# A change to a kernel

A Trainium2 kernel in raw Bass. Each change is traced through the code before it is run; then its result is given, and at the end why.

## The inputs

From the reference program:

~~~python
kernel_name = 'mk_gnn_preln_d2_gnn_r8_310ea3'
~~~

The reference program's inputs, by name, type and shape:

~~~text
x: float32 [6250, 64]
src: int32 [206250]
dst: int32 [206250]
L0_gnn_W1: float32 [64, 128]
L0_gnn_b1: float32 [128]
L0_gnn_W2: float32 [128, 128]
L0_gnn_b2: float32 [128]
L0_gnn_W3: float32 [128, 128]
L0_gnn_b3: float32 [128]
L0_gnn_W4: float32 [128, 64]
L0_gnn_b4: float32 [64]
L1_gnn_WM1: float32 [64, 128]
L1_gnn_bM1: float32 [128]
L1_gnn_WM2: float32 [128, 128]
L1_gnn_bM2: float32 [128]
L1_gnn_WM3: float32 [128, 64]
L1_gnn_bM3: float32 [64]
L1_gnn_WU1: float32 [128, 128]
L1_gnn_bU1: float32 [128]
L1_gnn_WU2: float32 [128, 128]
L1_gnn_bU2: float32 [128]
L1_gnn_WU3: float32 [128, 64]
L1_gnn_bU3: float32 [64]
~~~

## The kernel

This version passes the check below. Parts that the changes do not touch are left out, as marked.

~~~python
import numpy as np
import concourse.bass as bass
from concourse import mybir
from contextlib import ExitStack
FP32 = mybir.dt.float32
BF16 = mybir.dt.bfloat16
I32 = mybir.dt.int32
ALU = mybir.AluOpType
ACT = mybir.ActivationFunctionType
AX = mybir.AxisListType
P = 128
N = 6250
E = 206250
F = 64
H = 128
NW = -(-N // P)
NWP = -(-NW // 4) * 4
NB4 = NWP // 4
NT = -(-E // (P * P))
NCH = -(-E // P)
J = 38
COLS = NT * P + 40
XM = J - 1
# ... lines 24 to 30 stand in the diff
RB = 8192
FAR = 64 * P
SKIP = NT * P
KEPT = 64
assert J * P < RB and NW <= 64
class Phase:
    def __init__(self, nc, tag):
        self.nc, self.tag, self.ctx, self.sems = nc, tag, ExitStack(), []
    def sb(self, name, shape, dt=FP32):
        return self.ctx.enter_context(self.nc.sbuf_tensor(f"{self.tag}_{name}", shape, dt))
    def ps(self, name, shape, dt=FP32):
        return self.ctx.enter_context(self.nc.psum_tensor(f"{self.tag}_{name}", shape, dt))
    def sem(self, name):
        self.sems.append(self.ctx.enter_context(self.nc.semaphore(f"{self.tag}_{name}")))
        return self.sems[-1]
# ... lines 46 to 55 left out
def group_pairs(eng, row):
    return eng.value_load(row[0:1, 2 * NW:2 * NW + 1], min_val=NW // 2 - 2, max_val=GMAX // 2 - 2) + 2
def sort_edges(nc, tag, src, dst, dram, row, left):
    with ExitStack() as ctx:
        def sb(name, shape, dt):
            return ctx.enter_context(nc.sbuf_tensor(name, shape, dt))
        key = sb("key", [P, COLS], FP32)
# ... lines 63 to 65 left out
        tri = sb("tri", [P, P], BF16)
        ones = sb("ones", [P, P], BF16)
# ... lines 68 to 71 left out
        minus64w = sb("minus64w", [P, NW], FP32)
        with Phase(nc, "columns") as ph:
            tmp = ph.sb
            srow = tmp("srow", [P, NT, P], I32)
            drow = tmp("drow", [P, NT, P], I32)
            bits = tmp("bits", [P, NT, P], I32)
            hi = tmp("hi", [P, NT, P], I32)
            rows = [tmp(n, [P, NT, P], FP32) for n in ("key_row", "tile_row", "slow_row", "dlow_row")]
            dhi = tmp("dhi", [P, NT, P], FP32)
            dmax = tmp("dmax", [P, NT], FP32)
            dmin = tmp("dmin", [P, NT], FP32)
            cid1 = tmp("cid1", [P, NT], FP32)
            wgrid = tmp("wgrid", [P, NW, NT], FP32)
            hit = tmp("hit", [P, 2, NW, NT], FP32)
# ... lines 86 to 88 left out
            steps = tmp("steps", [NW, NCH // J + 1], FP32)
# ... lines 90 to 99 left out
            step = ph.sem("vector_steps")
# ... lines 101 to 111 left out
            with nc.Block() as block:
# ... lines 113 to 134 left out
                def _(pool):
                    nc.gpsimd.memset(drow[:, NT - 1, :], FAR).then_inc(padded, 1)
                    nc.gpsimd.memset(srow[:, NT - 1, :], 0).then_inc(padded, 1)
# ... lines 138 to 141 left out
                    nc.gpsimd.iota(minus64w[:, :], [[-64, NW]], 0, 0, **kw).then_inc(consts, 1)
                    nc.gpsimd.iota(cid1[:, :], [[P, NT]], 1, 1, **kw).then_inc(consts, 1)
                    nc.gpsimd.iota(wgrid[:, :, :], [[1, NW], [0, NT]], 0, 0, **kw).then_inc(consts, 1)
                    nc.gpsimd.iota(steps[:, :], [[J, NCH // J + 1]], 0, 0, **kw).then_inc(consts, 1)
# ... lines 146 to 149 left out
                    nc.gpsimd.memset(low[:, :, NT * P:COLS], 0.0).then_inc(consts, 1)
                @block.vector
                def _(dve):
                    done = [0]
                    def link(ins):
                        done[0] += 1
                        ins.then_inc(step, 1)
                        dve.wait_ge(step, done[0])
# ... lines 158 to 171 left out
                    link(v.tensor_scalar(hi[:, :, :], drow[:, :, :], 127, None, ALU.bitwise_and))
                    link(v.tensor_scalar(dlow_row[:, :, :], hi[:, :, :], 1.0, None, ALU.add))
                    rows_done = done[0]
                    assert rows_done == ROWS_DONE
                    v.tensor_reduce(dmax[:, :], dhi[:, :, :], AX.X, ALU.max)
                    link(v.tensor_reduce(dmin[:, :], dhi[:, :, :], AX.X, ALU.min))
                    wide = [P, NW, NT]
                    v.tensor_tensor(hit[:, 0, :, :], dmax[:, None, :].broadcast_to(wide), wgrid[:, :, :], ALU.is_ge)
                    link(v.tensor_tensor(hit[:, 1, :, :], dmin[:, None, :].broadcast_to(wide), wgrid[:, :, :], ALU.is_le))
                    link(v.tensor_scalar(dmax[:, :], cid1[:, :], float(-1 - NT * P), None, ALU.add))
                    v.tensor_tensor(hit[:, 0, :, :], hit[:, 0, :, :], dmax[:, None, :].broadcast_to(wide), ALU.mult)
                    link(v.tensor_tensor(hit[:, 1, :, :], hit[:, 1, :, :], cid1[:, None, :].broadcast_to(wide), ALU.mult))
                    v.tensor_reduce(ends[:, 0, :], hit[:, 0, :, :], AX.X, ALU.min)
                    link(v.tensor_reduce(ends[:, 1, :], hit[:, 1, :, :], AX.X, ALU.max))
                    assert done[0] == ENDS_DONE
                    for t in range(NT):
# ... lines 188 to 190 left out
                        v.tensor_copy(key[:, c], b[:, 0, :])
# ... lines 192 to 196 left out
                    link(v.tensor_scalar(span[:, 0:1], span[:, 0:1], float(NT * P), None, ALU.add))
                    link(v.tensor_tensor(span[:, 2:3], span[:, 1:2], span[:, 0:1], ALU.subtract))
                    link(v.tensor_scalar(stepped[:, :], steps[:, :], span[:, 2:3], None, ALU.is_lt))
                    link(v.tensor_reduce(span[:, 3:4], stepped[:, :], AX.X, ALU.add))
# ... lines 201 to 205 left out
                    link(v.tensor_scalar(pairs_i[:, 0:1], pe_tot[0:1, :], -3.0, None, ALU.add))
                    link(v.tensor_scalar(pairs_i[:, 1:2], pairs_i[:, 0:1], 1, None, ALU.logical_shift_right))
                    link(v.tensor_copy(pairs_f[:, 0:1], pairs_i[:, 1:2]))
                    v.tensor_copy(row[:, 2 * NW:2 * NW + 1], pairs_f[:, 0:1])
                    v.tensor_scalar(row[:, 2 * NW + 1:2 * NW + 2], pairs_f[:, 0:1], float(KEPT // 2 - 2), None, ALU.min)
                    v.tensor_scalar(row[:, 2 * NW + 2:2 * NW + 3], pairs_f[:, 0:1], 2.0, 4.0, ALU.mult, ALU.add).then_inc(table_done, 1)
                @block.tensor
                def _(pe):
                    pe.wait_ge(step, ROWS_DONE)
                    for t in range(NT):
                        if t >= 4:
                            pe.wait_ge(copied, t - 3)
                        for k in range(4):
                            last = nc.tensor.transpose(pt[t % 4][:, k, :], rows[k][:, t, :], ident[:, :])
                        last.then_inc(turned, 1)
                    pe.wait_ge(step, ENDS_DONE)
# ... lines 222 to 224 left out
                    nc.tensor.matmul(pe_tot[:, :], onesf[:, :], span[:, 3:4], start=True, stop=True).then_inc(summed, 1)
        ph = ctx.enter_context(Phase(nc, "sort"))
        sb, MAIN = ph.sb, 4 * MAIN_BLOCKS
        def pair(name, shape, dt):
            return [ph.sb(f"{name}{i}", shape, dt) for i in range(2)]
        grid_k = sb("grid_k", [P, P, J], BF16)
        grid_a = sb("grid_a", [P, NW, J], BF16)
        grid_x = sb("grid_x", [P, 3, J], FP32)
        grid_r = sb("grid_r", [P, SLOTS - MAIN], FP32)
        stage_key = sb("stage_key", [P, 2, J], BF16)
# ... lines 235 to 241 stand in the diff
        low_main = pair("low_main", [P, 2, J], BF16)
        low_f = sb("low_f", [P, 2, J])
        resets = sb("resets", [P, NW, J])
        ranks = sb("ranks", [P, NW, J])
        picked = sb("picked", [P, NW, J])
        rank = sb("rank", [P, J])
        fields = sb("fields", [P, 5, J], I32)
        row_of = pair("row_of", [P, J], BF16)
        is_main = sb("is_main", [P, J], BF16)
        is_extra = sb("is_extra", [P, J], BF16)
        xslot = pair("xslot", [P, J], FP32)
        nx_i = sb("nx_i", [P, 2, NW], I32)
        nx = sb("nx", [P, 3, NW])
        nx_end = pair("nx_end", [P, NW], FP32)
        nb_i = sb("nb_i", [P, 2], I32)
        nb_max = sb("nb_max", [P, 1])
        left_f = sb("left_f", [1, 2])
        ones_f = sb("ones_f", [P, NW])
        tile_rb = sb("tile_rb", [P, NW])
# ... lines 261 to 263 left out
        meta = pair("meta", [P, 4], I32)
        sorted_sb = pair("sorted_sb", [P, 2, SLOTS], BF16)
        ps_base = [ph.ps(f"ps_base{i}", [P, NW]) for i in range(2)]
        ps_cnt = [ph.ps(f"ps_cnt{i}", [P, NW]) for i in range(2)]
        ps_rank = ph.ps("ps_rank", [P, 7, J])
        ps_sorted = [ph.ps(f"ps_sorted{i}", [P, 2, SLOTS]) for i in range(2)]
        assert NW % 7 == 0
        sem = ph.sem
        grids = sem("grids_ready")
# ... lines 273 to 286 stand in the diff
        extra_ready = sem("extra_ready")
        main_ready = sem("main_ready")
        placed = sem("placed")
        meta_ready = sem("meta_ready")
        cargoed = sem("cargoed")
        permuted = sem("permuted")
        sorted_out = sem("sorted_copied")
        stored = [sem(f"stored{i}") for i in range(2)]
        rare_stored = [sem(f"rare_stored{i}") for i in range(2)]
        meta_stored = [sem(f"meta_stored{i}") for i in range(2)]
        passed = sem("passed")
        def over_groups(eng, body):
            n = group_pairs(eng, row)
            for b in range(2):
                body(b, b, True)
            with eng.Fori(1, n) as i:
                for b in range(2):
                    body(i * 2 + b, b, False)
# ... lines 305 to 349 stand in the diff
                nc.gpsimd.iota(grid_k[:, :, :], [[1, P], [0, J]], 0, 0, **kw)
                nc.gpsimd.iota(grid_x[:, :, :], [[1, 3], [0, J]], 1, 0, **kw)
                nc.gpsimd.iota(grid_r[:, :], [[1, SLOTS - MAIN]], MAIN - NW + 1, 0, **kw).then_inc(grids, 1)
                for b in range(2):
                    nc.gpsimd.memset(cargo[b][:, :, MAIN:SLOTS, :], 0.0).then_inc(zeroed, 1)
                dirty = [pool.alloc_register(f"pool_dirty{b}") for b in range(2)]
                for b in range(2):
                    pool.reg_mov(dirty[b], 0)
                copies = pool.alloc_register("pool_rare_groups")
                pool.reg_mov(copies, 1)
                def cargo_of(g, b, first):
# ... lines 361 to 366 stand in the diff
                    with pool.If(pool.snap(dirty[b], min_val=0, max_val=1) > 0):
                        nc.gpsimd.memset(cargo[b][:, :, MAIN:SLOTS, :], 0.0).then_inc(zeroed, 1)
                        pool.reg_mov(dirty[b], 0)
                    with pool.If(nb > MAIN_BLOCKS):
                        done = pool.snap(copies, min_val=1, max_val=1 << 20)
                        nc.gpsimd.tensor_copy(low_f[:, :, :], stage_low[:, b, :, :]).then_inc(rare_scalars, 1)
                        pool.wait_ge(rare_scalars, done)
                        pool.sem_inc(passed, 1)
                        for k in range(2):
                            for j in range(J):
                                nc.gpsimd.tensor_scalar(cargo[b][:, k, MAIN:SLOTS, j], grid_r[:, :], xslot[b][:, j:j + 1],
                                                        low_f[:, k, j:j + 1], ALU.is_equal, ALU.mult)
                        pool.reg_mov(dirty[b], 1)
                        pool.reg_add(copies, copies, 1)
                    for k in range(2):
                        last = nc.gpsimd.tensor_tensor(cargo[b][:, k, NW:MAIN, :], extra[b][:, :, :],
# ... lines 383 to 390 stand in the diff
            @block.vector
# ... lines 392 to 397 stand in the diff
                v.memset(ones_f[:, :], 1.0)
                dve.wait_ge(grids, 1)
                v.tensor_scalar(lane_x[:, 1:2], lane_x[:, 0:1], 0.0, None, ALU.is_ge).then_inc(lanes, 1)
                v.tensor_scalar(lane_x[:, 2:3], lane_x[:, 0:1], 0.0, None, ALU.is_lt).then_inc(lanes, 1)
# ... lines 402 to 413 stand in the diff
                                    row_of[b][:, None, :].broadcast_to([P, P, J]), ALU.is_equal).then_inc(placed, 1)
                def copy_out(g, b):
                    dve.wait_ge(permuted, g + 3)
                    dve.wait_ge(stored[b], (g - b) * 8 + 16)
                    dve.wait_ge(rare_stored[b], (g - b) * 8 + 16)
                    v.tensor_copy(sorted_sb[b][:, :, :], ps_sorted[b][:, :, :]).then_inc(sorted_out, 1)
                def ended_before(g, b):
                    v.tensor_scalar(ended[:, :], nx_end[b][:, 0:NW - 1], lane_x[:, 0:1], None, ALU.is_le).then_inc(meta_steps, 1)
                def count_ended(g, b):
                    dve.wait_ge(meta_steps, g * 2 + 1)
                    v.tensor_reduce(ended_n[:, :], ended[:, :], AX.X, ALU.add).then_inc(meta_steps, 1)
# ... lines 425 to 512 stand in the diff
                dve.wait_ge(lanes, 4)
# ... lines 514 to 564 stand in the diff
                n = over_groups(sp, store)
                for b in range(2):
                    sp.wait_ge(stored[b], n * 16 + 16)
                    sp.wait_ge(rare_stored[b], n * 16 + 16)
                    sp.wait_ge(meta_stored[b], n * 16)
                sp.sem_inc(passed, 1)
def known_pairs(eng, row):
    return eng.value_load(row[0:1, 2 * NW + 1:2 * NW + 2], min_val=NW // 2 - 2, max_val=KEPT // 2 - 2) + 2
def over_pairs(eng, row, body):
    n = known_pairs(eng, row)
    for b in range(2):
        body(b, b)
    with eng.Fori(1, n) as i:
        for b in range(2):
            body(i * 2 + b, b)
    return n
def aggregate(nc, tag, dram, row, parts, width, acc, build):
    with Phase(nc, tag) as ph:
        B = MAIN_BLOCKS
# ... lines 584 to 587 left out
        assert (B - 1) % RING == 0
# ... lines 589 to 613 left out
        def at_start(g, upto):
            return isinstance(g, int) and g < upto
# ... lines 616 to 625 left out
        with nc.Block() as block:
            @block.sync
            def _(sp):
                def load(g, b):
                    if not at_start(g, 2):
                        sp.wait_ge(added, g - 1)
                    sp.dma_start(metas[b][:, :, :].rearrange("o p k -> o (p k)"),
                                 dram["meta"][bass.ds(g, 1), :, :].rearrange("o p k -> o (p k)")).then_inc(meta_in[b], 16)
                    if build:
                        sp.dma_start(lists[b][:, :, :].rearrange("p k s -> p (k s)"),
                                     dram["main"][bass.ds(g, 1), :, :].rearrange("o p k -> (o p) k")).then_inc(list_in[b], 16)
# ... lines 637 to 652 left out
            def _(pool):
# ... lines 654 to 656 left out
                def fetch_tiles(g, b):
                    pool.wait_ge(meta_in[b], (g - b) * 8 + 16)
                    pool.sem_inc(meta_seen, 1)
# ... lines 660 to 662 left out
                    for x in range(3):
                        last = nc.gpsimd.tensor_copy(
                            xtiles[b][:, x, :].bitcast(I32),
                            parts[:, bass.ds(a[x], 1), :, :].rearrange("p o t f -> p (o t f)").bitcast(I32))
                    last.then_inc(tiles_ready, 1)
                over_pairs(pool, row, fetch_tiles)
            @block.vector
            def _(dve):
                v = nc.vector
                wreg = dve.alloc_register(f"{tag}_window")
                def load_window(g, b):
                    dve.wait_ge(meta_in[b], (g - b) * 8 + 16)
                    dve.sem_inc(meta_seen, 1)
                    dve.reg_mov(wreg, dve.value_load(metas[b][0:1, 0, 2:3], min_val=0, max_val=NW - 1))
                def add_group(g, b):
                    w = dve.snap(wreg, min_val=0, max_val=NW - 1)
                    dve.wait_ge(group_out, g + 1)
                    v.tensor_reduce(total[b][:, :], ps_out[b][:, :, :].rearrange("p t f -> p f t"), AX.X,
                                    ALU.add).then_inc(totalled, 1)
                    dve.wait_ge(totalled, g + 1)
                    to = acc[:, bass.ds(w, 1), :].rearrange("p o f -> p (o f)")
                    v.tensor_tensor(to, to, total[b][:, :], ALU.add).then_inc(added, 1)
# ... lines 685 to 706 left out
            def _(pe):
                def use(g, b, k):
# ... lines 709 to 716 left out
                    for c in range(4):
                        last = nc.tensor.matmul(ps_out[b][:, :, :], cnts[b][:, k, c, :], tile(b, 4 * k + c),
                                                start=(k == 0 and c == 0), stop=(k == B - 1 and c == 3))
                    if k == B - 1:
                        last.then_inc(group_out, 1)
                    elif not build and k % PIECE == PIECE - 1:
                        last.then_inc(piece_used, 1)
                def count_and_use(g, b):
                    for k in range(B):
# ... lines 726 to 728 left out
                        for c in range(4):
                            last = nc.tensor.matmul(ps_cnts[slot(k)][:, c, :], hot[slot(k)][:, 0, :, c],
                                                    hot[slot(k)][:, 1, :, c], start=True, stop=True)
                        last.then_inc(cnt_ready, 1)
# ... lines 733 to 745 left out
            if build:
                @block.scalar
                def _(act):
                    def copy_counts(g, b):
# ... lines 750 to 752 left out
                        for k in range(B):
                            act.wait_ge(cnt_ready, g * B + k + 1)
                            nc.scalar.activation(cnts[b][:, k, :, :], ps_cnts[slot(k)][:, :, :],
                                                 ACT.Identity).then_inc(cnt_copied, 1)
# ... lines 757 to 762 left out
                    act.sem_inc(meta_seen, 1)
def aggregate_rest(nc, tag, dram, row, left, parts, width, acc):
    with Phase(nc, tag) as ph:
        meta = ph.sb("meta", [1, P, 4], I32)
# ... lines 767 to 785 left out
        seen = {e: ph.sem(f"{e}_seen") for e in ("sp", "dve", "act", "pe")}
        def over_rest(eng, name, of_group, of_block):
            def registers(what):
# ... lines 789 to 793 left out
            def groups(lo, hi, first_block):
                with eng.Fori(lo, hi) as g:
                    if name == "sp":
                        for s in seen.values():
                            eng.wait_ge(s, g + 1)
                        eng.dma_start(meta[:, :, :].rearrange("o p k -> o (p k)"),
                                      dram["meta"][bass.ds(g, 1), :, :].rearrange("o p k -> o (p k)")).then_inc(meta_in, 16)
                    eng.wait_ge(meta_in, g * 16 + 16)
                    eng.sem_inc(passed, 1)
# ... lines 803 to 809 left out
                    eng.sem_inc(seen[name], 1)
# ... lines 811 to 816 left out
        with nc.Block() as block:
            @block.gpsimd
            def _(pool):
                nc.gpsimd.iota(grid4[:, :, :], [[1, P], [0, 4]], 1, 0,
                               allow_small_or_imprecise_dtypes=True).then_inc(grid_ready, 1)
                for s in seen.values():
                    pool.sem_inc(s, 1)
                pool.sem_inc(added, 1)
            @block.sync
            def _(sp):
                def load_columns(g, number, m):
                    sp.wait_ge(added, m)
                    sp.dma_start(cols[:, :, 0:4 * MAIN_BLOCKS],
                                 dram["main"][bass.ds(g, 1), :, :].rearrange("o p (k s) -> (o p) k s", k=2)).then_inc(main_in, 16)
                    sp.wait_ge(main_in, number * 16)
                    sp.sem_inc(passed, 1)
                    rare = sp.value_load(meta[0:1, 0, 1:2], min_val=0, max_val=SLOTS // 4)
                    with sp.If(rare > MAIN_BLOCKS):
                        sp.dma_start(cols[:, :, 4 * MAIN_BLOCKS:SLOTS],
                                     dram["rare"][bass.ds(g, 1), :, :].rearrange("o p (k s) -> (o p) k s", k=2)).then_inc(rare_in, 16)
                        sp.reg_add(rare_r, rare_r, 16)
                        sp.wait_ge(rare_in, sp.snap(rare_r, min_val=16, max_val=1 << 24))
                        sp.sem_inc(passed, 1)
                    sp.sem_inc(cols_ready, 1)
# ... lines 841 to 844 left out
            def _(dve):
# ... lines 846 to 849 left out
                def start(g, number, m):
                    dve.reg_mov(wreg, dve.value_load(meta[0:1, 0, 2:3], min_val=0, max_val=NW - 1))
                    dve.wait_ge(cols_ready, number)
                    dve.sem_inc(passed, 1)
                def add_block(t, m):
# ... lines 855 to 859 left out
                    v.tensor_reduce(total[:, :], ps_out[:, :, :].rearrange("p t f -> p f t"), AX.X,
                                    ALU.add).then_inc(totalled, 1)
                    dve.wait_ge(totalled, m)
                    to = acc[:, bass.ds(w, 1), :].rearrange("p o f -> p (o f)")
                    v.tensor_tensor(to, to, total[:, :], ALU.add).then_inc(added, 1)
                    dve.wait_ge(added, m + 1)
                    dve.sem_inc(passed, 1)
                over_rest(dve, "dve", start, add_block)
            @block.scalar
            def _(act):
                def copy_counts(t, m):
                    act.wait_ge(cnt_ready, m)
                    nc.scalar.activation(cnts[:, :, :], ps_cnts[:, :, :], ACT.Identity).then_inc(cnt_copied, 1)
                over_rest(act, "act", lambda g, number, m: None, copy_counts)
            @block.tensor
            def _(pe):
                def use(t, m):
                    pe.wait_ge(hot_ready, m)
                    for c in range(4):
                        last = nc.tensor.matmul(ps_cnts[:, c, :], hot[:, 0, :, c], hot[:, 1, :, c], start=True, stop=True)
                    last.then_inc(cnt_ready, 1)
                    tiles = []
                    for c in range(4):
                        a = pe.value_load(meta[0:1, bass.ds(t * 4 + c, 1), 0:1].rearrange("o s k -> o (s k)"),
                                          min_val=0, max_val=NW - 1)
                        tiles.append(parts[:, bass.ds(a, 1), :, :].rearrange("p o t f -> p (o t) f"))
                    pe.wait_ge(cnt_copied, m)
                    for c in range(4):
                        last = nc.tensor.matmul(ps_out[:, :, :], cnts[:, c, :], tiles[c], start=(c == 0), stop=(c == 3))
                    last.then_inc(block_out, 1)
                over_rest(pe, "pe", lambda g, number, m: None, use)
def normalize(nc, tag, x, out, scratch):
    with Phase(nc, tag) as ph:
        stats = ph.sb("stats", [P, 4, NWP])
        eps = ph.sb(f"eps", [P, 1])
        step = ph.sem(f"normalize_steps")
        rooted = ph.sem(f"rooted")
        with nc.Block() as block:
            @block.vector
            def _(dve):
                v = nc.vector
                done = [0]
                def link(ins):
                    done[0] += 1
                    ins.then_inc(step, 1)
                    dve.wait_ge(step, done[0])
# ... lines 906 to 916 left out
            def _(act):
                act.wait_ge(step, 5)
                nc.scalar.activation(stats[:, 3, :], stats[:, 2, :], ACT.Sqrt, bias=eps[:, 0:1], scale=1.0 / F).then_inc(rooted, 1)
def split_parts(nc, tag, x, parts, scratch):
    with Phase(nc, tag) as ph:
        half = [ph.sem(f"split{i}") for i in range(4)]
        with nc.Block() as block:
# ... lines 924 to 929 left out
            def _(dve):
                v = nc.vector
                dve.wait_ge(half[0], 1)
                v.tensor_tensor(scratch, x, parts[:, :, 0, :], ALU.subtract).then_inc(half[1], 1)
                dve.wait_ge(half[2], 1)
                dve.wait_ge(half[1], 1)
                v.tensor_tensor(parts[:, :, 2, :], scratch, parts[:, :, 1, :], ALU.subtract).then_inc(half[3], 1)
                dve.wait_ge(half[3], 1)
def perceptron(nc, tag, ident, x, hidden, last, width, finish):
    with Phase(nc, tag) as ph:
# ... lines 940 to 964 left out
        with nc.Block() as block:
            @block.tensor
            def _(pe):
                def turn(n, b):
                    pe.wait_ge(fetched, n + 1)
                    pe.sem_inc(seen, 1)
# ... lines 971 to 991 left out
            def _(pool):
                pool.sem_inc(copied, 2)
                def fetch(n, b):
                    pool.wait_ge(copied, n + 1)
                    nc.gpsimd.tensor_copy(xs[b][:, :, :], x[:, bass.ds(n * 4, 4), :]).then_inc(fetched, 1)
                over_batches(pool, [fetch])
            @block.scalar
            def _(act):
                def relu(m):
                    def run(n, b):
                        act.wait_ge(product[m], n + 1)
                        nc.scalar.activation(hid[b][m][:, :], ps_h[b][:, :], ACT.Relu, bias=hidden[m][1]).then_inc(relued[m], 1)
# ... lines 1004 to 1006 left out
            def _(dve):
                dve.sem_inc(finished, 2)
# ... lines 1009 to 1019 left out
def gnn(nc, a, out):
    with ExitStack() as ctx:
        def sb(name, shape, dt=FP32):
            return ctx.enter_context(nc.sbuf_tensor(name, shape, dt))
        MAIN = 4 * MAIN_BLOCKS
        dram = {
            "main": nc.dram_tensor("main_columns", [GMAX, P, 2 * MAIN], BF16).ap(),
            "rare": nc.dram_tensor("rare_columns", [GMAX, P, 2 * (SLOTS - MAIN)], BF16).ap(),
            "meta": nc.dram_tensor("group_tables", [GMAX, P, 4], I32).ap(),
            "window": nc.dram_tensor("window_table", [2 * NW], I32).ap(),
            "counts": nc.dram_tensor("edge_counts", [KEPT, P, MAIN * P], BF16).ap(),
        }
        row = sb("row", [1, 2 * NW + 3], I32)
# ... lines 1033 to 1036 left out
        weight, bias = {}, {}
# ... lines 1038 to 1049 left out
        with nc.sbuf_tensor("ramp", [P, P], FP32) as ramp, nc.sbuf_tensor("lane", [P, 1], FP32) as lane, nc.Block() as block:
            @block.sync
            def _(sp):
                loads = 0
                for name in _INS[3:]:
# ... lines 1055 to 1060 left out
                    else:
                        sp.dma_start(bias[name][:, :], a[name].rearrange("(f o) -> f o", o=1)).then_inc(loaded, 16)
# ... lines 1063 to 1085 left out
        def biased(name, out_of, width, relu=False):
            def finish(dve, n, ps, sem):
                v = nc.vector
                to = out_of[:, bass.ds(n * 4, 4), :]
                ins = v.tensor_tensor(to, ps[:, :, :], Bc[name][:, None, :].broadcast_to([P, 4, width]), ALU.add)
                if not relu:
                    return ins
                ins.then_inc(sem, 1)
# ... lines 1094 to 1125 left out
def residual(nc, bias, x, to, scratch):
    def finish(dve, n, ps, sem):
        v = nc.vector
        mid = scratch[:, bass.ds(n * 4, 4), :]
        v.tensor_tensor(mid, ps[:, :, :], bias[:, None, :].broadcast_to([P, 4, F]), ALU.add).then_inc(sem, 1)
# ... lines 1131 to 1151 left out
~~~

## The check

Each version is built for the chip and then run in the instruction-level simulator with its race detector on. The run must end, and the outputs must be finite and agree with the reference within bounds. A version can fail by a data race, a semaphore race, a deadlock, NaN or inf, wrong values, a read of memory that it has not written, or a refusal by the build. The simulator fills memory that was never written with NaN and refuses most reads of bytes that still belong to an earlier tile.

## Change 1, to the kernel above

~~~diff
--- before.py
+++ after.py
@@ -24,7 +24,8 @@
 SLOTS = -(-(NW + XM) // 4) * 4
 XS = SLOTS - NW
 MAIN_BLOCKS = -(-(NW + 3) // 4)
-GROUP_STEPS = 18
+COUNT_STEPS = 7
+RANK_STEPS = 8
 ROWS_DONE = 10
 ENDS_DONE = 15
 GMAX = NW * -(-NCH // J) + 3
@@ -235,7 +236,8 @@
         stage_tile = sb("stage_tile", [P, 2, J], BF16)
         stage_low = sb("stage_low", [P, 2, 2, J], BF16)
         stage_win = sb("stage_win", [P, 2, 1], FP32)
-        bucket = pair("bucket", [P, NW, J], BF16)
+        bucket = sb("bucket", [P, 2, NW, J], BF16)
+        bucket_kept = sb("bucket_kept", [P, 2, NW, J], BF16)
         place = pair("place", [P, P, J], BF16)
         cargo = pair("cargo", [P, 2, SLOTS, J], BF16)
         extra = pair("extra", [P, 3, J], BF16)
@@ -273,14 +275,20 @@
         lanes = sem("lanes_ready")
         zeroed = sem("rare_columns_zeroed")
         staged = sem("staged")
+        key_staged = sem("key_staged")
+        key_free = sem("key_free")
+        bucket_copied = sem("bucket_copied")
         stage_free_pool = sem("stage_free_pool")
         stage_free_dve = sem("stage_free_dve")
         bucketed = sem("bucketed")
         based = sem("based")
+        count_steps = sem("count_steps")
+        scanned = sem("scanned")
         steps = sem("rank_steps")
         meta_steps = sem("meta_steps")
         resets_set = sem("resets_set")
         nb_ready = sem("nb_ready")
+        nb_seen = sem("nb_seen")
         picked_ready = sem("picked_ready")
         summed = sem("ranks_summed")
         rare_scalars = sem("rare_scalars")
@@ -305,45 +313,65 @@
             return n
         def over_groups_peeled(eng, body):
             n = group_pairs(eng, row)
-            body(0, 0, True, True, False)
-            body(1, 1, False, True, False)
+            body(0, 0, 0, 2)
+            body(1, 1, 1, 2)
             with eng.Fori(1, n - 1) as i:
-                body(i * 2, 0, False, False, False)
-                body(i * 2 + 1, 1, False, False, False)
-            body(n * 2 - 2, 0, False, False, False)
-            body(n * 2 - 1, 1, False, False, True)
+                body(i * 2, 0, 2, 2)
+                body(i * 2 + 1, 1, 2, 2)
+            body(n * 2 - 2, 0, 2, 1)
+            body(n * 2 - 1, 1, 2, 0)
             return n
         with nc.Block() as block:
             @block.scalar
             def _(act):
-                def stage(b, col, w):
+                registers = {n: act.alloc_register(f"act_{n}") for n in ("number", "column", "column_before", "window_before")}
+                def value(name, least, most):
+                    return act.snap(registers[name], min_val=least, max_val=most)
+                def stage_key_of(col, w):
+                    m = value("number", 1, GMAX)
+                    act.wait_ge(key_free, m)
+                    nc.scalar.activation(stage_key[:, bass.ds((m + 1) & 1, 1), :].rearrange("p o j -> p (o j)"),
+                                         key[:, bass.ds(col, J)], ACT.Identity,
+                                         bias=minus64w[:, bass.ds(w, 1)]).then_inc(key_staged, 1)
+                def stage_rest(m, col, w):
+                    b = (m + 1) & 1
                     def of(t):
                         return t[:, bass.ds(b, 1), :].rearrange("p o j -> p (o j)")
-                    nc.scalar.activation(of(stage_key), key[:, bass.ds(col, J)], ACT.Identity, bias=minus64w[:, bass.ds(w, 1)])
+                    act.wait_ge(stage_free_pool, m)
+                    act.wait_ge(stage_free_dve, m)
                     nc.scalar.activation(of(stage_tile), tile_of[:, bass.ds(col, J)], ACT.Identity)
                     nc.scalar.activation(of(stage_win), window_no[:, bass.ds(w, 1)], ACT.Identity)
                     nc.scalar.activation(stage_low[:, bass.ds(b, 1), :, :].rearrange("p o k j -> p (o k) j"), low[:, :, bass.ds(col, J)],
                                          ACT.Identity).then_inc(staged, 1)
-                g_r = act.alloc_register("act_group")
-                col_r = act.alloc_register("act_column")
-                def stage_next(col, w):
-                    g = act.snap(g_r, min_val=0, max_val=GMAX)
-                    act.wait_ge(stage_free_pool, g + 1)
-                    act.wait_ge(stage_free_dve, g + 1)
-                    stage(g & 1, col, w)
-                act.reg_mov(g_r, 0)
+                    act.wait_ge(bucketed, m)
+                    act.wait_ge(cargoed, m)
+                    nc.scalar.activation(bucket_kept[:, bass.ds(b, 1), :, :].rearrange("p o a j -> p (o a j)"),
+                                         bucket[:, bass.ds(b, 1), :, :].rearrange("p o a j -> p (o a j)"),
+                                         ACT.Identity).then_inc(bucket_copied, 1)
+                def stage_before():
+                    stage_rest(value("number", 2, GMAX) - 1, value("column_before", 0, SKIP), value("window_before", 0, NW - 1))
+                act.reg_mov(registers["number"], 1)
+                act.reg_mov(registers["column_before"], 0)
+                act.reg_mov(registers["window_before"], 0)
                 with act.Fori(0, NW) as w:
-                    act.reg_mov(col_r, act.value_load(row[0:1, bass.ds(w * 2, 1)], min_val=0, max_val=NT * P))
+                    act.reg_mov(registers["column"], act.value_load(row[0:1, bass.ds(w * 2, 1)], min_val=0, max_val=NT * P))
                     n = act.value_load(row[0:1, bass.ds(w * 2 + 1, 1)], min_val=1, max_val=NCH // J + 1)
                     with act.Fori(0, n):
-                        stage_next(act.snap(col_r, min_val=0, max_val=SKIP), w)
-                        act.reg_add(g_r, g_r, 1)
-                        act.reg_add(col_r, col_r, J)
-                stage_next(SKIP, NW - 1)
+                        stage_key_of(value("column", 0, SKIP), w)
+                        with act.If(value("number", 1, GMAX) > 1):
+                            stage_before()
+                        act.reg_mov(registers["column_before"], registers["column"])
+                        act.reg_mov(registers["window_before"], w)
+                        act.reg_add(registers["column"], registers["column"], J)
+                        act.reg_add(registers["number"], registers["number"], 1)
+                stage_key_of(SKIP, NW - 1)
+                stage_before()
+                stage_rest(value("number", 1, GMAX), SKIP, NW - 1)
             @block.gpsimd
             def _(pool):
                 kw = dict(allow_small_or_imprecise_dtypes=True)
                 pool.sem_inc(stage_free_pool, 2)
+                pool.sem_inc(cargoed, 2)
                 nc.gpsimd.iota(grid_a[:, :, :], [[1, NW], [0, J]], 0, 0, **kw)
                 nc.gpsimd.iota(tile_rb[:, :], [[RB, NW]], 0, 0, **kw)
                 nc.gpsimd.iota(lane_x[:, 0:1], [[0, 1]], -NW, 1, **kw)
@@ -361,6 +389,7 @@
                     pool.wait_ge(nb_ready, g + 1)
                     pool.sem_inc(passed, 1)
                     nb = pool.value_load(meta[b][0:1, 1:2], min_val=0, max_val=SLOTS // 4)
+                    pool.sem_inc(nb_seen, 1)
                     pool.wait_ge(extra_ready, g + 1)
                     pool.wait_ge(permuted, g + 1)
                     pool.sem_inc(passed, 1)
@@ -383,8 +412,9 @@
                                                        stage_low[:, b, k, None, :].broadcast_to([P, 3, J]), ALU.mult)
                     last.then_inc(stage_free_pool, 1)
                     pool.wait_ge(main_ready, g + 1)
+                    pool.wait_ge(bucket_copied, g + 1)
                     for k in range(2):
-                        last = nc.gpsimd.tensor_tensor(cargo[b][:, k, 0:NW, :], bucket[b][:, :, :],
+                        last = nc.gpsimd.tensor_tensor(cargo[b][:, k, 0:NW, :], bucket_kept[:, b, :, :],
                                                        low_main[b][:, k, None, :].broadcast_to([P, NW, J]), ALU.mult)
                     last.then_inc(cargoed, 1)
                 over_groups(pool, cargo_of)
@@ -392,6 +422,7 @@
             def _(dve):
                 v = nc.vector
                 dve.sem_inc(stage_free_dve, 2)
+                dve.sem_inc(key_free, 2)
                 dve.sem_inc(sorted_out, 2)
                 v.memset(resets[:, :, :], 0.0)
                 v.memset(nb_max[:, :], 0.0)
@@ -402,12 +433,15 @@
                 dve.wait_ge(lanes, 2)
                 v.tensor_tensor(lane_x[:, 2:3], lane_x[:, 2:3], part[:, :], ALU.mult).then_inc(lanes, 1)
                 dve.wait_ge(lanes, 3)
-                def to_bucket(g, b, first):
-                    dve.wait_ge(staged, g + 1)
-                    if not first:
-                        dve.wait_ge(cargoed, g - 1)
-                    v.tensor_tensor(bucket[b][:, :, :], grid_a[:, :, :],
+                def to_bucket(g, b):
+                    dve.wait_ge(key_staged, g + 1)
+                    if not (isinstance(g, int) and g < 2):
+                        dve.wait_ge(bucket_copied, g - 1)
+                        dve.wait_ge(picked_ready, g - 1)
+                    v.tensor_tensor(bucket[:, b, :, :], grid_a[:, :, :],
                                     stage_key[:, b, None, :].broadcast_to([P, NW, J]), ALU.is_equal).then_inc(bucketed, 1)
+                    dve.wait_ge(bucketed, g + 1)
+                    dve.sem_inc(key_free, 1)
                 def place_rows(g, b):
                     dve.wait_ge(permuted, g + 1)
                     v.tensor_tensor(place[b][:, :, :], grid_k[:, :, :],
@@ -425,88 +459,105 @@
                 def column_tile(g, b):
                     dve.wait_ge(meta_steps, g * 2 + 2)
                     v.tensor_scalar(meta[b][:, 0:1], ended_n[:, :], lane_x[:, 1:2], lane_x[:, 2:3], ALU.mult, ALU.add).then_inc(meta_ready, 1)
-                def group(g, b, head, first, last):
+                def table_of(g, b):
+                    def window():
+                        dve.wait_ge(staged, g + 1)
+                        v.tensor_copy(meta[b][:, 2:4], stage_win[:, b, :].broadcast_to([P, 2]))
+                    return [window, lambda: ended_before(g, b), lambda: count_ended(g, b), lambda: column_tile(g, b)]
+                def counts(g, b, first, between):
+                    done = [0]
+                    between = list(between)
+                    def step(ins):
+                        ins.then_inc(count_steps, 1)
+                        done[0] += 1
+                        if between:
+                            between.pop(0)()
+                        dve.wait_ge(count_steps, g * COUNT_STEPS + done[0])
+                    dve.wait_ge(based, g + 1)
+                    step(v.tensor_scalar(nx_i[:, 0, :], ps_cnt[b][:, :], 128.0, -1.0, ALU.max, ALU.add))
+                    step(v.tensor_scalar(nx_i[:, 1, :], nx_i[:, 0, :], 7, None, ALU.logical_shift_right))
+                    step(v.tensor_copy(nx[:, 0, :], nx_i[:, 1, :]))
+                    step(v.tensor_tensor_scan(nx_end[b][:, :], ones_f[:, :], nx[:, 0, :], 0.0, ALU.mult, ALU.add))
+                    v.tensor_copy(nb_i[:, 0:1], nx_end[b][:, NW - 1:NW])
+                    step(v.tensor_tensor(nx[:, 1, :], nx_end[b][:, :], nx[:, 0, :], ALU.subtract))
+                    v.tensor_scalar(nb_i[:, 1:2], nb_i[:, 0:1], 2, None, ALU.logical_shift_right)
+                    step(v.scalar_tensor_tensor(nx[:, 2, :], nx[:, 1, :], float(RB), tile_rb[:, :], ALU.mult, ALU.add))
+                    if not first:
+                        dve.wait_ge(meta_stored[b], (g - b) * 8)
+                        dve.wait_ge(nb_seen, g - 1)
+                    v.tensor_scalar(meta[b][:, 1:2], nb_i[:, 1:2], float(MAIN_BLOCKS), None, ALU.add).then_inc(nb_ready, 1)
+                    v.tensor_tensor(resets[:, :, 0], nx[:, 2, :], ps_base[b][:, :], ALU.add).then_inc(resets_set, 1)
+                    dve.wait_ge(nb_ready, g + 1)
+                    step(v.tensor_tensor(nb_max[:, :], nb_max[:, :], meta[b][:, 1:2], ALU.max))
+                    for f in between:
+                        f()
+                    assert done[0] == COUNT_STEPS
+                def scan(g, b):
+                    dve.wait_ge(resets_set, g + 1)
+                    v.tensor_tensor_scan(ranks[:, :, :].rearrange("p a j -> p (a j)"),
+                                         resets[:, :, :].rearrange("p a j -> p (a j)"),
+                                         bucket[:, b, :, :].rearrange("p a j -> p (a j)"),
+                                         0.0, ALU.max, ALU.add).then_inc(scanned, 1)
+                    dve.wait_ge(scanned, g + 1)
+                    v.tensor_tensor(picked[:, :, :], ranks[:, :, :], bucket[:, b, :, :], ALU.mult).then_inc(picked_ready, 1)
+                def rows_and_slots(g, b):
                     done = [0]
                     def step(ins):
                         ins.then_inc(steps, 1)
                         done[0] += 1
                         return done[0]
                     def after(number):
-                        dve.wait_ge(steps, g * GROUP_STEPS + number)
-                    before = (lambda f, *a: None) if head else (lambda f, *a: f(g - 1, 1 - b, *a))
-                    dve.wait_ge(based, g + 1)
-                    a = step(v.tensor_scalar(nx_i[:, 0, :], ps_cnt[b][:, :], 128.0, -1.0, ALU.max, ALU.add))
-                    before(ended_before)
-                    after(a)
-                    a = step(v.tensor_scalar(nx_i[:, 1, :], nx_i[:, 0, :], 7, None, ALU.logical_shift_right))
-                    before(count_ended)
-                    after(a)
-                    a = step(v.tensor_copy(nx[:, 0, :], nx_i[:, 1, :]))
-                    before(column_tile)
-                    after(a)
-                    a = step(v.tensor_tensor_scan(nx_end[b][:, :], ones_f[:, :], nx[:, 0, :], 0.0, ALU.mult, ALU.add))
-                    if not first:
-                        copy_out(g - 2, b)
-                    after(a)
-                    a = step(v.tensor_tensor(nx[:, 1, :], nx_end[b][:, :], nx[:, 0, :], ALU.subtract))
-                    v.tensor_copy(nb_i[:, 0:1], nx_end[b][:, NW - 1:NW])
-                    after(a)
-                    a = step(v.scalar_tensor_tensor(nx[:, 2, :], nx[:, 1, :], float(RB), tile_rb[:, :], ALU.mult, ALU.add))
-                    after(a)
-                    c = step(v.tensor_scalar(nb_i[:, 1:2], nb_i[:, 0:1], 2, None, ALU.logical_shift_right))
-                    v.tensor_tensor(resets[:, :, 0], nx[:, 2, :], ps_base[b][:, :], ALU.add).then_inc(resets_set, 1)
-                    after(c)
-                    if not first:
-                        dve.wait_ge(meta_stored[b], (g - b) * 8)
-                    v.tensor_scalar(meta[b][:, 1:2], nb_i[:, 1:2], float(MAIN_BLOCKS), None, ALU.add).then_inc(nb_ready, 1)
-                    dve.wait_ge(resets_set, g + 1)
-                    a = step(v.tensor_tensor_scan(ranks[:, :, :].rearrange("p a j -> p (a j)"),
-                                                  resets[:, :, :].rearrange("p a j -> p (a j)"),
-                                                  bucket[b][:, :, :].rearrange("p a j -> p (a j)"),
-                                                  0.0, ALU.max, ALU.add))
-                    dve.wait_ge(nb_ready, g + 1)
-                    v.tensor_tensor(nb_max[:, :], nb_max[:, :], meta[b][:, 1:2], ALU.max)
-                    after(a)
-                    v.tensor_tensor(picked[:, :, :], ranks[:, :, :], bucket[b][:, :, :], ALU.mult).then_inc(picked_ready, 1)
-                    before(place_rows)
-                    v.tensor_copy(meta[b][:, 2:3], stage_win[:, b, :])
-                    v.tensor_copy(meta[b][:, 3:4], stage_win[:, b, :])
+                        dve.wait_ge(steps, g * RANK_STEPS + number)
                     dve.wait_ge(summed, g + 1)
                     a = step(v.tensor_reduce(rank[:, :], ps_rank[:, :, :].rearrange("p a j -> p j a"), AX.X, ALU.add))
                     after(a)
                     a = step(v.tensor_scalar(fields[:, 0, :], rank[:, :], -1.0, None, ALU.add))
-                    if not last:
-                        to_bucket(g + 1, 1 - b, head)
                     after(a)
-                    r = step(v.tensor_scalar(fields[:, 1, :], fields[:, 0, :], 127, None, ALU.bitwise_and))
+                    v.tensor_scalar(fields[:, 1, :], fields[:, 0, :], 127, None, ALU.bitwise_and)
                     q = step(v.tensor_scalar(fields[:, 4, :], fields[:, 0, :], RB - 1, None, ALU.bitwise_and))
-                    f = step(v.tensor_scalar(fields[:, 2, :], fields[:, 0, :], 13, None, ALU.arith_shift_right))
+                    v.tensor_scalar(fields[:, 2, :], fields[:, 0, :], 13, None, ALU.arith_shift_right)
                     after(q)
                     q = step(v.tensor_scalar(fields[:, 3, :], fields[:, 4, :], 7, None, ALU.arith_shift_right))
                     v.tensor_copy(row_of[b][:, :], fields[:, 1, :])
                     after(q)
                     m = step(v.tensor_scalar(is_main[:, :], fields[:, 3, :], 0.0, None, ALU.is_equal))
                     x = step(v.tensor_tensor(xslot[b][:, :], fields[:, 2, :], fields[:, 3, :], ALU.add))
+                    dve.wait_ge(staged, g + 1)
                     after(m)
                     v.tensor_tensor(low_main[b][:, :, :], stage_low[:, b, :, :],
                                     is_main[:, None, :].broadcast_to([P, 2, J]), ALU.mult).then_inc(main_ready, 1)
                     e = step(v.scalar_tensor_tensor(is_extra[:, :], rank[:, :], 0.0, is_main[:, :], ALU.is_gt, ALU.is_gt))
                     after(x)
                     v.tensor_tensor(xslot[b][:, :], xslot[b][:, :], stage_tile[:, b, :], ALU.subtract).then_inc(stage_free_dve, 1)
+                    after(e)
                     dve.wait_ge(stage_free_dve, g + 3)
                     x = step(v.tensor_tensor(xslot[b][:, :], xslot[b][:, :], is_extra[:, :], ALU.mult))
                     after(x)
                     v.tensor_tensor(extra[b][:, :, :], grid_x[:, :, :],
                                     xslot[b][:, None, :].broadcast_to([P, 3, J]), ALU.is_equal).then_inc(extra_ready, 1)
                     dve.sem_inc(passed, 1)
-                    assert done[0] == GROUP_STEPS
-                to_bucket(0, 0, True)
+                    assert done[0] == RANK_STEPS
+                def group(g, b, before, behind):
+                    scan(g, b)
+                    if before:
+                        place_rows(g - 1, 1 - b)
+                    others = table_of(g, b)
+                    if before == 2:
+                        others.append(lambda: copy_out(g - 2, b))
+                    if behind:
+                        counts(g + 1, 1 - b, before == 0, others)
+                    else:
+                        for f in others:
+                            f()
+                    if behind == 2:
+                        to_bucket(g + 2, b)
+                    rows_and_slots(g, b)
+                for b in range(2):
+                    to_bucket(b, b)
+                counts(0, 0, True, [])
                 n = over_groups_peeled(dve, group)
                 place_rows(n * 2 - 1, 1)
-                ended_before(n * 2 - 1, 1)
                 copy_out(n * 2 - 2, 0)
-                count_ended(n * 2 - 1, 1)
-                column_tile(n * 2 - 1, 1)
                 copy_out(n * 2 - 1, 1)
                 v.tensor_scalar(left_f[:, 0:1], nb_max[0:1, :], float(MAIN_BLOCKS), None, ALU.is_gt)
                 v.tensor_scalar(left_f[:, 1:2], row[0:1, 2 * NW + 2:2 * NW + 3], float(KEPT), None, ALU.is_gt).then_inc(lanes, 1)
@@ -514,51 +565,52 @@
                 v.tensor_tensor(left[:, :], left_f[:, 0:1], left_f[:, 1:2], ALU.max)
             @block.tensor
             def _(pe):
-                def base(g, b, first):
+                def base(g, b):
                     pe.wait_ge(bucketed, g + 1)
-                    if not first:
+                    if not (isinstance(g, int) and g < 2):
                         pe.wait_ge(resets_set, g - 1)
                     for j in range(J):
-                        nc.tensor.matmul(ps_base[b][:, :], tri[:, :], bucket[b][:, :, j],
+                        nc.tensor.matmul(ps_base[b][:, :], tri[:, :], bucket[:, b, :, j],
                                          start=(j == 0), stop=(j == J - 1))
                     for j in range(J):
-                        last = nc.tensor.matmul(ps_cnt[b][:, :], ones[:, :], bucket[b][:, :, j],
+                        last = nc.tensor.matmul(ps_cnt[b][:, :], ones[:, :], bucket[:, b, :, j],
                                                 start=(j == 0), stop=(j == J - 1))
                     last.then_inc(based, 1)
                 def permute(g, b):
                     pe.wait_ge(placed, g + 1)
-                    pe.wait_ge(cargoed, g + 1)
+                    pe.wait_ge(cargoed, g + 3)
                     pe.wait_ge(stage_free_pool, g + 3)
                     pe.wait_ge(sorted_out, g + 1)
                     for j in range(J):
                         last = nc.tensor.matmul(ps_sorted[b][:, :, :], place[b][:, :, j], cargo[b][:, :, :, j],
                                                 start=(j == 0), stop=(j == J - 1))
                     last.then_inc(permuted, 1)
-                def group(g, b, head, first, last):
+                def group(g, b, before, behind):
                     pe.wait_ge(picked_ready, g + 1)
                     for i in range(NW // 7):
                         end = nc.tensor.matmul(ps_rank[:, :, :], ident[:, :], picked[:, 7 * i:7 * i + 7, :],
                                                start=(i == 0), stop=(i == NW // 7 - 1))
                     end.then_inc(summed, 1)
-                    if not last:
-                        base(g + 1, 1 - b, head)
-                    if not head:
+                    if before:
                         permute(g - 1, 1 - b)
+                    if behind == 2:
+                        base(g + 2, b)
                 pe.sem_inc(permuted, 2)
-                base(0, 0, True)
+                for b in range(2):
+                    base(b, b)
                 n = over_groups_peeled(pe, group)
                 permute(n * 2 - 1, 1)
             @block.sync
             def _(sp):
                 def store(g, b, first):
+                    sp.wait_ge(meta_ready, g + 1)
+                    sp.dma_start(dram["meta"][bass.ds(g, 1), :, :].rearrange("o p k -> (o p) k"),
+                                 meta[b][:, :]).then_inc(meta_stored[b], 16)
                     sp.wait_ge(sorted_out, g + 3)
                     sp.dma_start(dram["main"][bass.ds(g, 1), :, :].rearrange("o p (k s) -> (o p) k s", k=2),
                                  sorted_sb[b][:, :, 0:MAIN]).then_inc(stored[b], 16)
                     sp.dma_start(dram["rare"][bass.ds(g, 1), :, :].rearrange("o p (k s) -> (o p) k s", k=2),
                                  sorted_sb[b][:, :, MAIN:SLOTS]).then_inc(rare_stored[b], 16)
-                    sp.wait_ge(meta_ready, g + 1)
-                    sp.dma_start(dram["meta"][bass.ds(g, 1), :, :].rearrange("o p k -> (o p) k"),
-                                 meta[b][:, :]).then_inc(meta_stored[b], 16)
                 for b in range(2):
                     sp.sem_inc(stored[b], 16)
                     sp.sem_inc(rare_stored[b], 16)
~~~

### Trace

1. Hunks in order.
- Constants: `GROUP_STEPS` becomes `COUNT_STEPS = 7` and `RANK_STEPS = 8`.
- Buffers: `bucket` becomes one [P,2,NW,J] tile; `bucket_kept` is new.
- Semaphores: `key_staged`, `key_free`, `bucket_copied`, `count_steps`, `scanned`, `nb_seen`.
- Peeling: `body(g, b, before, behind)`.
- ScalarE: key staging runs one group ahead; the rest is staged later, then `bucket` is copied.
- GpSimd: `cargoed` starts at 2, `nb_seen` is added, and cargo reads `bucket_kept`.
- VectorE: `to_bucket` runs two groups ahead; `counts` one ahead; `scan`, `rows_and_slots` and `table_of` are split out.
- TensorE: `base` two ahead, `cargoed` at g + 3.
- SP: the meta store goes before the main and rare stores.

2. Step counts. `counts` calls `step` for max, shift, copy, scan, subtract, scalar_tensor_tensor and nb_max: 7. `rows_and_slots` calls it for reduce, minus one, mask, shift, is_main, xslot, is_extra and xslot times is_extra: 8. Both asserts hold. Unlinked neighbours (`nb_i`, `fields[:, 1]`, `fields[:, 2]`) precede a linked op on strict-FIFO VectorE, and their readers come after that op's wait. For `nb_i[:, 1:2]` the covering wait is step 6.

3. Key slots. ScalarE's group g has m = g + 1 and slot (m + 1) & 1 = g & 1. `key_free` starts at 2 and is g + 3 after `to_bucket(g)`. m = 3 overwrites slot 0 after value 3, so after `bucketed` 1. Closed by `dve.wait_ge(bucketed, g + 1)` before the increment.

4. Bucket slots. `to_bucket(2)` overwrites slot 0. Readers of group 0: TensorE base (`counts(0)` waited `based` 1), the scan (`scanned` 1), picked (`picked_ready` 1) and the ScalarE copy (`bucket_copied` 1). All four are waited for. `bucket_kept` slot 0 is rewritten by m = 3 after `cargoed` 3 = 2 + cargo(0), and GpSimd reads it after `bucket_copied` g + 1.

5. Does dropping `wait_ge(cargoed, g - 1)` from `to_bucket` expose `low_main[b]`, `extra[b]` and `xslot[b]`, which cargo(g - 2) reads while `rows_and_slots(g)` writes? For g >= 2, `copy_out(g - 2, b)` runs earlier in the same group, waiting `permuted` g + 1, hence permute(g - 2), which waited `cargoed` g + 1 = cargo(g - 2). This includes the last two groups, which have no `to_bucket`. Closed.

6. Stage buffers. `stage_rest(m)` waits both free counts at m. Group g's release, value g + 3, is the subtract, which VectorE issues after `window()` and `low_main`; so `stage_win`, `stage_low` and `stage_tile` are all read. GpSimd's release follows its `stage_low` reads.

7. Meta slot. `counts(2)` waits `meta_stored[0]` 16 and `nb_seen` 1. Can SP be stuck? For `counts(3)` in group 2, `meta_stored[1]` 16 needs store(1), behind store(0), which needs `sorted_out` 3. The between list has window, three table ops and `copy_out(0)` fifth, popped at step 5; the meta wait comes after step 6. So store(0) proceeds, then store(1) with `meta_ready` 2 from group 1. At `counts(2)` there is no copy_out, but store(0) now sends meta first. A middle trip g repeats `counts(3)`. Had SP kept the old order, `counts(2)` would wait on copy_out(0) of group 2; the hunk removes that cycle.

8. ScalarE order: key 1, key 2, rest 1, key 3, rest 2. Group 0: VectorE buckets 0 and 1, TensorE bases both, scan 0, `counts(1)`, whose window waits `staged` 1: rest 1 has `stage_free_*` 2. Then `to_bucket(2)` needs key 3 (`key_free` 3, met) and `bucket_copied` 1 (`cargoed` 2 >= 1, met). Middle g: rest(g + 1) needs the GpSimd extras of g - 2 and cargo g - 2, which need rows g - 2 and permute g - 4. All are earlier work, so no cycle appears.

9. The last trips. In the `pairs_i` lines, floor((tot - 3)/2) + 2 = ceil(tot/2) pairs. ScalarE stages tot real groups plus one SKIP group, m = tot + 1, and then executes `act.wait_ge(bucketed, m)`. With tot odd, 2n = tot + 1 and the wait is met; `cargoed` reaches 2n + 2. With tot even, `bucketed` stops at tot and ScalarE would wait for ever; the old `stage_next` waited only on free counts that start at 2. So parity matters. tot sums, over 49 windows, the steps of J = 38 columns. E/N is 33, so about 33 columns per window if edges come grouped by destination, one step each: tot = 49, n = 25, 50 groups, met. `KEPT = 64` against 49 windows fits that. Unordered destinations would give 43 steps each, 2107, also odd. A mixed layout could be even; the input maker is not printed. This remains a possible, not a shown, hang.

10. Peeled ends. g = 2n - 2 has behind 1: counts(2n - 1), no bucket. g = 2n - 1 has behind 0: table ops run bare, with `count_ended` and `column_tile` carrying their own waits. The last `to_bucket` and `base` are g + 2 = 2n - 1. Copies: 2n - 3 in the last group, then 2n - 2 and 2n - 1. Complete.

11. PSUM. `base(g + 2)` rewrites `ps_base[b]` and `ps_cnt[b]` after `resets_set` g + 1, and `counts(g)` read `ps_cnt[b]` earlier in order. Now VectorE reads `ps_cnt[1-b]` while TensorE writes `ps_rank` or, at the start, while base(1) runs against `counts(0)`. The Trainium skill says a shared bank and quadrant collides. Seven tensors fit eight banks if each has its own; `ps_sorted0` of 704 bytes after 784 + 1064 would straddle a bank if they were packed tightly, so tight packing is not in use. Whether the small ones share a bank is not printed; this is a residual doubt.

12. Other buffers. `picked` is rewritten after `summed` of the previous group. `resets` column 0 is written in `counts(g + 1)` after `scanned`. `place[b]` waits `permuted` g + 1. `nx_end[b]` is read in `table_of(g)`, before `counts(g + 2)`. `nb_seen` follows the `value_load` on the same sequencer.

13. Legality and space. The ScalarE copies are bf16 in SBUF; GpSimd touches no PSUM; the [P,1] to [P,2] broadcast only repeats a source. `bucket_kept` adds 2 × 49 × 38 × 2 = 7448 bytes per partition; the outer total cannot be formed.

14. Weighing. The ring buffers and SP order close. The riskiest new access is the ScalarE rewrite of `bucket_kept`, closed by `act.wait_ge(cargoed, m)`. What remains is the final `bucketed` wait under an even total, and bank sharing; on the likely total of 49 the wait is met. The forecast is a pass, with a hang as the main alternative.

Verdict before the run: it passes the check (chance of passing: 71 in 100).

### Result

The version passed the check.

## Why change 1 passed

A near version failed with a data race:

~~~text
RaceCondition: Single-core race (core 0)
WRITE(sort_meta0) without proper synchronization with prior op READ(sort_meta0) which is Pool_sequencer instruction #72, but this WRITE is only synchronized with Pool_sequencer instructions through #62.
Prior Instruction I-629 :  PL TensorLoad out=[R[Pool_tmp_load_sort_meta0_628]] in=[dt.int32@sort_meta0_set+1:[[4, 1], [1, 1]]] 
[cut]
~~~

From that version to this one:

~~~diff
--- before.py
+++ after.py
@@ -289,4 +289,5 @@
         resets_set = sem("resets_set")
         nb_ready = sem("nb_ready")
+        nb_seen = sem("nb_seen")
         picked_ready = sem("picked_ready")
         summed = sem("ranks_summed")
@@ -389,4 +390,5 @@
                     pool.sem_inc(passed, 1)
                     nb = pool.value_load(meta[b][0:1, 1:2], min_val=0, max_val=SLOTS // 4)
+                    pool.sem_inc(nb_seen, 1)
                     pool.wait_ge(extra_ready, g + 1)
                     pool.wait_ge(permuted, g + 1)
@@ -483,4 +485,5 @@
                     if not first:
                         dve.wait_ge(meta_stored[b], (g - b) * 8)
+                        dve.wait_ge(nb_seen, g - 1)
                     v.tensor_scalar(meta[b][:, 1:2], nb_i[:, 1:2], float(MAIN_BLOCKS), None, ALU.add).then_inc(nb_ready, 1)
                     v.tensor_tensor(resets[:, :, 0], nx[:, 2, :], ps_base[b][:, :], ALU.add).then_inc(resets_set, 1)
~~~

The fragile place is column 1 of `meta[b]`. GpSimd loads it with `value_load(meta[b][0:1, 1:2], ...)`, and VectorE rewrites it two groups later.

In the kernel before the change, `copy_out(g - 2, b)` ran ahead of that write in the same group. It waited for `permuted` g + 1, and permute(g - 2) had waited for cargo(g - 2), which follows the load.

Now `counts(g, b)` runs during group g - 1, where the newest copy is `copy_out(g - 3, 1 - b)`, so that chain reaches only group g - 3. `meta_stored[b]` orders only SP's read. The new order therefore needs `dve.wait_ge(nb_seen, g - 1)`, met by the `pool.sem_inc(nb_seen, 1)` placed after the load. For `counts(2)`, `nb_seen` 1 means the load of group 0 is done.

The near version lacks these lines. Its message names a WRITE of `sort_meta0` against a Pool TensorLoad (I-629) at element 1, synchronized only through #62. The writing instruction is cut off. It is likely the `meta[b][:, 1:2]` write, the only printed write of that column.

The rule, from the message, is that a rewrite must be ordered after the sequencer's load. A chip run is not run.

The trace in hindsight. No step that decides the result is false; step 13's "The ScalarE copies are bf16" is too wide, since `stage_win` is declared FP32. Steps 7 and 12 decided the key point only in part: they count "`nb_seen` 1" and place the increment after the `value_load`, but never say that moving `counts` ahead of `copy_out` had removed the old protection. Step 14 names `bucket_kept` as riskiest instead.

Step 9's even-total hang is still in the passing version: with tot even, `bucketed` stops at tot while the last `stage_rest` waits for tot + 1. The run shows only that its own input did not meet it; an even total is not run. That step assumed an input layout, and some deciding lines are left out. Step 11 left the bank layout open; no conflict was reported in this run.

To carry over. When a write is moved ahead of a wait that had covered it indirectly, list every reader of the buffer, including a sequencer's `value_load`, and check that each still has a wait. A store's completion semaphore does not by itself cover another engine's read of the same buffer, here GpSimd's `value_load`.
